# A change to a kernel

A Trainium2 kernel in Tile for eight cores. Each change is traced through the code before it is run; then its result is given, and at the end why.

## The inputs

From the reference program:

~~~python
kernel_name = 'mk_prb_d1_jaxref_r8_948615'
~~~

The reference program's inputs, by name, type and shape, before any split over the cores:

~~~text
L0_attn_x: bfloat16 [8, 512, 128]
L0_attn_Wq: bfloat16 [128, 128]
L0_attn_Wk: bfloat16 [128, 128]
L0_attn_Wv: bfloat16 [128, 128]
L0_ffn_gate_w: bfloat16 [32, 128]
L0_ffn_e_bias: bfloat16 [32]
L0_ffn_up_w: bfloat16 [32, 64, 128]
L0_ffn_down_w: bfloat16 [32, 128, 64]
L0_ffn_shared_up_w: bfloat16 [256, 128]
L0_ffn_shared_down_w: bfloat16 [128, 256]
~~~

## The kernel

This version passes the check below.

~~~python
import math
import numpy as np
import concourse.bass as bass
import concourse.tile as tile
from concourse import mybir
from concourse.masks import make_identity
from concourse.libnrt import (
    PhysicalAddress,
    get_dma_mask_from_physical,
    logical_to_physical_core_id,
)
F32 = mybir.dt.float32
BF16 = mybir.dt.bfloat16
AF = mybir.ActivationFunctionType
ALU = mybir.AluOpType
AX = mybir.AxisListType
ENG = mybir.EngineType
P = 128
NC_ = 4
H = 16
HD = 8
E = 32
NEG = -3.0e38
def input_shard_spec():
    return {"L0_attn_x": (("core_a", "core_b", "hbm"), None, None)}
def _tables():
    p = np.arange(P)
    mask = ((p % 32) // HD)[:, None] == np.arange(4)[None, :]
    theta = 1.0 / 10000.0 ** (np.arange(0, HD, 2, dtype=np.float64) / HD)
    ang = np.arange(8, dtype=np.float64)[:, None] * theta[None, :]
    g = np.concatenate(
        [(np.cos(ang) + np.sin(ang)) ** 2, (np.cos(ang) - np.sin(ang)) ** 2], axis=1
    ) / math.sqrt(HD)
    rope = np.tile(g, (1, H))
    tab = rope.T[:, :, None] * mask[:, None, :]
    return tab.reshape(P, 32).astype(np.float32)
def kernel(tc, ins, outs):
    nc = tc.nc
    x = ins["L0_attn_x"]
    out = outs[0]
    tab_d = nc.inline_tensor(_tables(), name="tabt")
    from contextlib import ExitStack
    with ExitStack() as st:
        cp = st.enter_context(tc.sbuf_pool(name="const", bufs=1))
        wp = st.enter_context(tc.sbuf_pool(name="work", bufs=3))
        pp = st.enter_context(tc.psum_pool(name="ps", bufs=1))
        def T(shape, dt, name):
            return cp.tile(shape, dt, name=name)
        recv = [T([P, 8, P], BF16, f"recv{c}") for c in range(NC_)]
        cc = st.enter_context(
            tc.collective(
                replica_groups=[list(range(8))],
                shared_outs=[r[:] for r in recv],
                sems=NC_,
            )
        )
        xs = T([P, NC_, P], BF16, "xs")
        nc.sync.dma_start(out=xs[:], in_=x[0].rearrange("(p c) d -> p c d", c=NC_))
        nc.scalar.preload_act_table_set("natural_log_exp_and_others")
        wk = T([P, P], BF16, "wk")
        wq = T([P, P], BF16, "wq")
        wv = T([P, P], BF16, "wv")
        nc.scalar.dma_start(out=wk[:], in_=ins["L0_attn_Wk"][:, :])
        nc.sync.dma_start(out=wq[:], in_=ins["L0_attn_Wq"][:, :])
        tab = T([P, 32], F32, "tab")
        nc.scalar.dma_start(out=tab[:], in_=tab_d[:, :])
        up = T([P, 16, P], BF16, "up")
        nc.sync.dma_start(
            out=up[:], in_=ins["L0_ffn_up_w"].rearrange("e i h -> (e i) h").rearrange("(p a) h -> p a h", a=16)
        )
        nc.scalar.dma_start(out=wv[:], in_=ins["L0_attn_Wv"][:, :])
        gw = T([E, P], BF16, "gw")
        nc.sync.dma_start(out=gw[:], in_=ins["L0_ffn_gate_w"][:, :])
        dn = T([P, E, 64], BF16, "dn")
        nc.sync.dma_start(out=dn[:], in_=ins["L0_ffn_down_w"].rearrange("e h i -> h e i"))
        su = T([P, 2, P], BF16, "su")
        nc.sync.dma_start(out=su[:], in_=ins["L0_ffn_shared_up_w"].rearrange("(p b) h -> p b h", b=2))
        identt = T([P, P], BF16, "ident")
        make_identity(nc, identt[:])
        ident = identt[:]
        vaug = T([P, NC_, H, HD + 1], BF16, "vaug")
        nc.gpsimd.memset(vaug[:, :, :, HD : HD + 1], 1.0)
        pid = nc.gpsimd.partition_id()
        rm = T([P, 4], F32, "rm")
        nc.gpsimd.tensor_copy(rm[:], tab[:, bass.ds(pid * 4, 4)])
        eb = T([P, E], BF16, "eb")
        nc.gpsimd.dma_start(
            out=eb[:], in_=ins["L0_ffn_e_bias"].rearrange("(o e) -> o e", o=1).to_broadcast([P, E])
        )
        sd = T([P, 2 * P], BF16, "sd")
        nc.gpsimd.dma_start(out=sd[:], in_=ins["L0_ffn_shared_down_w"][:, :])
        eps = T([P, 1], F32, "eps")
        nc.vector.memset(eps[:], 1e-5)
        lneps = T([P, 1], F32, "lneps")
        nc.vector.memset(lneps[:], 1e-20 / 2.5)
        ones = T([P, P], BF16, "ones")
        nc.vector.memset(ones[:], 1.0)
        def psum(tag, shape, dt, bufs):
            return pp.tile(shape, dt, tag=tag, name=tag, bufs=bufs)
        def tmp_ps(shape, dt):
            return psum("u", shape, dt, 2)
        ms = tc.manual_schedule(engines={ENG.PE, ENG.Activation, ENG.DVE, ENG.Pool})
        ms.__enter__()
        st6 = T([P, NC_, 6], F32, "st6")
        mv = T([P, NC_, 2], F32, "mv")
        lnv = T([P, NC_], F32, "lnv")
        rstd = T([P, NC_], F32, "rstd")
        xn = T([P, NC_, P], BF16, "xn")
        nc.vector.bn_stats(st6[:, 0, :], xs[:, 0, :])
        nc.vector.bn_aggr(mv[:, 0, :], st6[:, 0, :])
        nc.scalar.activation(lnv[:, 0:1], mv[:, 0, 1:2], AF.Ln, bias=eps[:])
        nc.scalar.activation(rstd[:, 0:1], lnv[:, 0:1], AF.Exp, scale=-0.5)
        for c in range(1, NC_):
            nc.vector.bn_stats(st6[:, c, :], xs[:, c, :])
        for c in range(1, NC_):
            nc.vector.bn_aggr(mv[:, c, :], st6[:, c, :])
        nc.scalar.activation(lnv[:, 1:4], mv[:, 1:4, 1], AF.Ln, bias=eps[:])
        nc.scalar.activation(rstd[:, 1:4], lnv[:, 1:4], AF.Exp, scale=-0.5)
        def xn_chunk(eng, c):
            eng.tensor_scalar(
                xn[:, c, :], xs[:, c, :], mv[:, c, 0:1], rstd[:, c : c + 1], ALU.subtract, ALU.mult
            )
        xn_chunk(nc.vector, 0)
        for c in range(1, NC_):
            xn_chunk(nc.gpsimd, c)
        xT_ps = tmp_ps([P, NC_, P], BF16)
        for c in range(NC_):
            nc.tensor.transpose(xT_ps[:, c, :], xs[:, c, :], ident)
        wT_ps = psum("y", [P, 3, P], BF16, 1)
        for j, w in enumerate((wk, wq, wv)):
            nc.tensor.transpose(wT_ps[:, j, :], w[:], ident)
        wT = T([P, 3, P], BF16, "wT")
        nc.scalar.copy(wT[:], wT_ps[:])
        xT = T([P, NC_ * P], BF16, "xT")
        nc.vector.tensor_copy(xT[:], xT_ps[:].rearrange("p c t -> p (c t)"))
        xnT = T([P, NC_ * P], BF16, "xnT")
        KT = T([P, NC_ * P], BF16, "KT")
        QT = T([P, NC_, P], BF16, "QT")
        Qm = [T([P, 4, P], BF16, f"Qm{c}") for c in range(NC_)]
        def chunk_T(c):
            ps = tmp_ps([P, P], BF16)
            nc.tensor.transpose(ps[:], xn[:, c, :], ident)
            dst = xnT[:, c * P : (c + 1) * P]
            if c == 0:
                nc.scalar.copy(dst, ps[:])
            else:
                nc.vector.tensor_copy(dst, ps[:])
        def chunk_proj(c):
            ps = psum("s", [P, 3, P], F32, 2) if c < 2 else tmp_ps([P, 3, P], F32)
            xc = xnT[:, c * P : (c + 1) * P]
            for j in range(2):
                nc.tensor.matmul(ps[:, j, :], wT[:, j, :], xc, start=True, stop=True)
            nc.tensor.matmul(ps[:, 2, :], xc, wT[:, 2, :], start=True, stop=True)
            return ps
        def chunk_evac(c, ps):
            kd = KT[:, c * P : (c + 1) * P]
            if c == 0:
                nc.scalar.copy(kd, ps[:, 0, :])
                for i in range(4):
                    if i < 2:
                        nc.scalar.mul(Qm[0][:, i, :], ps[:, 1, :], rm[:, i : i + 1])
                    else:
                        nc.vector.tensor_scalar(
                            Qm[0][:, i, :], ps[:, 1, :], rm[:, i : i + 1], None, ALU.mult
                        )
            else:
                nc.vector.tensor_copy(kd, ps[:, 0, :])
            nc.vector.tensor_copy(
                vaug[:, c, :, 0:HD], ps[:, 2, :].rearrange("p (h d) -> p h d", d=HD)
            )
            if c:
                nc.vector.tensor_copy(QT[:, c, :], ps[:, 1, :])
                for i in range(4):
                    nc.gpsimd.tensor_scalar(
                        Qm[c][:, i, :], QT[:, c, :], rm[:, i : i + 1], None, ALU.mult
                    )
        units = [(c, kt, jj) for c in range(NC_) for kt in range(NC_) for jj in range(2)]
        NU = len(units)
        s_t = {}
        p_t = {}
        o_t = {}
        tn = [None] * NC_
        def QK(n):
            if n >= NU:
                return
            c, kt, jj = units[n]
            s_t[n] = psum("s", [P, 2, 512], F32, 2)
            for k in range(2):
                j = jj * 2 + k
                nc.tensor.matmul(
                    s_t[n][:, k, :],
                    KT[32 * j : 32 * j + 32, kt * P : (kt + 1) * P],
                    Qm[c][32 * j : 32 * j + 32].rearrange("p i q -> p (i q)"),
                    start=True, stop=True,
                )
        def EXP(n):
            p_t[n] = wp.tile([P, 8, P], BF16, tag="pt", name="pt")
            nc.scalar.activation(
                p_t[n][:].rearrange("p i q -> p (i q)"), s_t[n][:].rearrange("p a b -> p (a b)"), AF.Exp
            )
        def PV(n):
            c, kt, jj = units[n]
            if n % 8 == 0:
                o_t[c] = psum("o", [P, H, HD + 1], F32, 1)
            o_ps = o_t[c]
            for k in range(8):
                h = jj * 8 + k
                nc.tensor.matmul(
                    o_ps[:, h, :], p_t[n][:, k, :], vaug[:, kt, h, :],
                    start=(n % 8 == 0 and k == 0), stop=(n % 8 == 7 and k == 7), skip_group_check=True,
                )
            if n % 8 == 7:
                rd = wp.tile([P, H], F32, tag="rd", name="rd")
                nc.vector.reciprocal(rd[:], o_ps[:, :, HD])
                tn[c] = T([P, H, HD], F32, f"tn{c}")
                nc.vector.tensor_tensor(
                    tn[c][:], o_ps[:, :, 0:HD], rd[:].unsqueeze(2).to_broadcast([P, H, HD]), ALU.mult
                )
        upT = T([P, 18, P], BF16, "upT")
        dnT = T([P, 18, P], BF16, "dnT")
        dflat = dn[:].rearrange("p e i -> p (e i)").rearrange("p (q a) -> p a q", a=16)
        sdv = sd[:].rearrange("p (q b) -> p b q", b=2)
        def wtrans(which, g):
            tp = tmp_ps([P, 6, P], BF16)
            for k in range(6):
                a = g * 6 + k
                if which == 0:
                    src = up[:, a, :] if a < 16 else su[:, a - 16, :]
                else:
                    src = dflat[:, a, :] if a < 16 else sdv[:, a - 16, :]
                nc.tensor.transpose(tp[:, k, :], src, ident)
            nc.vector.tensor_copy((dnT if which else upT)[:, g * 6 : g * 6 + 6, :], tp[:])
        B3 = [P, NC_, E]
        G = NC_ * 8
        gT = T([P, E], BF16, "gT")
        sg = T([P, E], F32, "sg")
        t1 = T(B3, F32, "t1")
        lg = T(B3, F32, "lg")
        en = T(B3, F32, "en")
        sc = T(B3, F32, "sc")
        sq = T(B3, F32, "sq")
        scb = T(B3, F32, "scb")
        mx = T([P, G, 2], F32, "mx")
        sm = T([P, G, 2], F32, "sm")
        gs = T([P, NC_, 8], F32, "gs")
        gsf = gs[:].rearrange("p c g -> p (c g)")
        g2 = T([P, G], F32, "g2")
        top = T([P, NC_, 8], F32, "top")
        rep = T([P, NC_, 8], F32, "rep")
        gm = T([P, NC_, 8], F32, "gm")
        msc = T(B3, F32, "msc")
        etop = T([P, NC_, 8], F32, "etop")
        erep = T(B3, F32, "erep")
        wsel = T(B3, F32, "wsel")
        ws = T([P, NC_], F32, "ws")
        lw = T([P, NC_], F32, "lw")
        wr = T([P, NC_], F32, "wr")
        cm = T(B3, BF16, "cm")
        cm4 = T([P, NC_, E, 4], BF16, "cm4")
        C = T([P, NC_ * P], BF16, "C")
        V = nc.vector
        def r_logits():
            gT_ps = tmp_ps([P, E], BF16)
            nc.tensor.transpose(gT_ps[:], gw[:], ident[0:E, 0:E])
            V.tensor_copy(gT[:], gT_ps[:])
            lg_ps = psum("o", [P, NC_ + 1, E], F32, 1)
            nc.tensor.matmul(lg_ps[:, NC_, :], ones[:], gT[:], start=True, stop=True)
            for c in range(NC_):
                nc.tensor.matmul(lg_ps[:, c, :], xT[:, c * P : (c + 1) * P], gT[:], start=True, stop=True)
            V.tensor_copy(sg[:], lg_ps[:, NC_, :])
            V.tensor_tensor(
                t1[:], sg[:].unsqueeze(1).to_broadcast(B3), mv[:, :, 0].unsqueeze(2).to_broadcast(B3), ALU.mult
            )
            V.tensor_tensor(t1[:], lg_ps[:, 0:NC_, :], t1[:], ALU.subtract)
            V.tensor_tensor(lg[:], t1[:], rstd[:].unsqueeze(2).to_broadcast(B3), ALU.mult)
            V.tensor_scalar(lg[:], lg[:], -80.0, None, ALU.max)
        def r_act():
            nc.scalar.activation(en[:], lg[:], AF.Exp, scale=-1.0)
            nc.scalar.activation(en[:], en[:], AF.Ln, bias=1.0)
            nc.scalar.activation(sc[:], en[:], AF.Exp, scale=-1.0)
            nc.scalar.activation(sq[:], en[:], AF.Exp, scale=-0.5)
        def r1():
            V.tensor_tensor(scb[:], sc[:], eb[:].unsqueeze(1).to_broadcast(B3), ALU.add)
        v4 = scb[:].rearrange("p c (g t w) -> p (c g) t w", t=2, w=2)
        def r2():
            V.tensor_tensor(mx[:], v4[:, :, :, 0], v4[:, :, :, 1], ALU.max)
            V.tensor_tensor(sm[:], v4[:, :, :, 0], v4[:, :, :, 1], ALU.add)
        def r3():
            V.tensor_tensor(gsf, mx[:, :, 0], mx[:, :, 1], ALU.add)
            V.tensor_tensor(g2[:], sm[:, :, 0], sm[:, :, 1], ALU.max)
        def r4():
            V.tensor_tensor(gsf, gsf, g2[:], ALU.max)
        def r5():
            for c in range(NC_):
                V.max(top[:, c, :], gs[:, c, :])
            V.memset(top[:, :, 4:8], NEG)
        def r6():
            for c in range(NC_):
                V.match_replace(rep[:, c, :], top[:, c, :], gs[:, c, :], NEG)
        def r7():
            V.tensor_scalar(gm[:], rep[:], NEG, None, ALU.is_equal)
        def r8():
            V.tensor_tensor(
                msc[:].rearrange("p c (g w) -> p c g w", w=4),
                scb[:].rearrange("p c (g w) -> p c g w", w=4),
                gm[:].unsqueeze(3).to_broadcast([P, NC_, 8, 4]),
                ALU.mult,
            )
        def r9():
            for c in range(NC_):
                V.max(etop[:, c, :], msc[:, c, :])
            V.memset(etop[:, :, 6:8], NEG)
        def r10():
            for c in range(NC_):
                V.match_replace(erep[:, c, :], etop[:, c, :], msc[:, c, :], NEG)
        def r11():
            V.scalar_tensor_tensor(wsel[:], erep[:], NEG, sc[:], ALU.is_equal, ALU.mult)
            V.scalar_tensor_tensor(sq[:], erep[:], NEG, sq[:], ALU.is_equal, ALU.mult)
        def r12():
            V.reduce_sum(ws[:], wsel[:], axis=AX.X)
        def r13():
            nc.scalar.activation(lw[:], ws[:], AF.Ln, scale=1.0 / 2.5, bias=lneps[:])
            nc.scalar.activation(wr[:], lw[:], AF.Exp, scale=-0.5)
        def r14():
            V.tensor_tensor(cm[:], sq[:], wr[:].unsqueeze(2).to_broadcast(B3), ALU.mult)
        def r15():
            V.tensor_copy(cm4[:], cm[:].unsqueeze(3).to_broadcast([P, NC_, E, 4]))
            C_ps = tmp_ps([P, NC_, P], BF16)
            for c in range(NC_):
                nc.tensor.transpose(
                    C_ps[:, c, :], cm4[:, c].rearrange("p e w -> p (e w)"), ident
                )
            V.tensor_copy(C[:], C_ps[:].rearrange("p c t -> p (c t)"))
        y_box = []
        r_box = {}
        def moe_y():
            y_ps = psum("y", [P, NC_, P], F32, 1)
            nc.tensor.matmul(
                y_ps[:].rearrange("p c d -> p (c d)"), ident, xs[:].rearrange("p c d -> p (c d)"),
                start=True, stop=False, skip_group_check=True,
            )
            y_box.append(y_ps)
        def moe_up(a):
            u = tmp_ps([P, 512], F32)
            nc.tensor.matmul(u[:], upT[:, a, :], xnT[:], start=True, stop=True)
            r = wp.tile([P, 512], BF16, tag="r", name="r")
            if a < 16:
                V.scalar_tensor_tensor(r[:], u[:], 0.0, C[:], ALU.max, ALU.mult)
            else:
                V.tensor_scalar(r[:], u[:], 0.0, None, ALU.max)
            h = wp.tile([P, 512], BF16, tag="h", name="h", bufs=5)
            nc.gpsimd.tensor_tensor(h[:], r[:], r[:], ALU.mult)
            r_box[a] = h
        def moe_down(a, last):
            h = r_box[a]
            for c in range(NC_):
                nc.tensor.matmul(
                    y_box[0][:, c, :], h[:, c * P : (c + 1) * P], dnT[:, a, :],
                    start=False, stop=(last and c == NC_ - 1), skip_group_check=True,
                )
        chunk_T(0)
        ps0 = chunk_proj(0)
        chunk_evac(0, ps0)
        r_logits()
        chunk_T(1)
        ps1 = chunk_proj(1)
        chunk_evac(1, ps1)
        QK(0)
        QK(1)
        jobs = [16, 17] + list(range(16))
        ups = {}
        downs = {}
        up_steps = [5, 6] + [8, 9, 10, 11, 12, 13, 15, 16, 17, 18, 20, 21, 22, 23, 25, 26]
        for a, n in zip(jobs, up_steps):
            ups.setdefault(n, []).append(a)
            downs.setdefault(n + 3, []).append(a)
        def chunk(c):
            def f():
                chunk_T(c)
                chunk_evac(c, chunk_proj(c))
            return f
        extras = {
            0: [r_act, chunk(2), r1],
            1: [chunk(3), r2, r3],
            2: [r4, lambda: wtrans(0, 2), r5, r6],
            3: [r7, lambda: wtrans(1, 2), r8, r9],
            4: [r10, lambda: wtrans(0, 0), r11, moe_y],
            5: [r12, lambda: wtrans(1, 0)],
            6: [r13, r14, r15, lambda: wtrans(0, 1)],
            7: [lambda: wtrans(1, 1)],
        }
        for n in range(NU):
            EXP(n)
            QK(n + 2)
            PV(n)
            for f in extras.get(n, []):
                f()
            for a in ups.get(n, []):
                moe_up(a)
            for a in downs.get(n, []):
                moe_down(a, a == jobs[-1])
        mine = []
        for c in range(NC_):
            m = T([P, P], BF16, f"mine{c}")
            V.tensor_tensor(m[:], tn[c][:].rearrange("p h d -> p (h d)"), y_box[0][:, c, :], ALU.add)
            mine.append(m)
        ms.__exit__(None, None, None)
        outv = out.rearrange("r (p c) d -> p r c d", c=NC_)
        for arm in tc.SwitchCoreId([ENG.Pool, ENG.SP], n=512):
            me = arm.logical % 8
            base = arm.logical - me
            phys = [logical_to_physical_core_id(base + r, arm.node_id_4) for r in range(8)]
            assert phys[me] == arm.pa.phys, (phys, me, arm.pa.phys)
            masks = [get_dma_mask_from_physical(phys[r], phys[0]) for r in range(8)]
            if me:
                pa = PhysicalAddress.from_phys(phys[0], node_id=arm.node_id_4)
                for c in range(NC_):
                    cc.remote_dma(
                        recv[c][:, me, :], mine[c][:], remote_sem=cc.sems[c],
                        pid=pa.pnc, routing_id=pa.rid, dma_engine_mask=masks[me],
                    )
            else:
                cc.wait_entry_barrier(synchronizes=[r[:] for r in recv])
                for c in range(NC_):
                    nc.sync.dma_start(out=outv[:, 0, c, :], in_=mine[c][:])
                    cc.wait_inc(
                        cc.sems[c], sum(bin(masks[r]).count("1") for r in range(1, 8)), acquire=[recv[c][:]]
                    )
                    nc.sync.dma_start(out=outv[:, 1:, c, :], in_=recv[c][:, 1:, :])
~~~

## The check

Each version is built for the chip and then run in the instruction-level simulator with its race detector on. The run must end, and the outputs must be finite and agree with the reference within bounds. A version can fail by a data race, a semaphore race, a deadlock, NaN or inf, wrong values, a read of memory that it has not written, or a refusal by the build. The simulator fills memory that was never written with NaN and refuses most reads of bytes that still belong to an earlier tile. Tile gives a tile its slot at its first write; tiles of one tag take their slots in the order in which the code first writes them, while other ready work may be reordered; a deadlock over slots is found when the kernel is built.

## Change 1, to the kernel above

~~~diff
--- before.py
+++ after.py
@@ -1,4 +1,5 @@
 import math
+import ml_dtypes
 import numpy as np
 import concourse.bass as bass
 import concourse.tile as tile
@@ -25,20 +26,22 @@
     return {"L0_attn_x": (("core_a", "core_b", "hbm"), None, None)}
 def _tables():
     p = np.arange(P)
-    mask = ((p % 32) // HD)[:, None] == np.arange(4)[None, :]
+    mask = ((p % 64) // HD)[:, None] == np.arange(8)[None, :]
     theta = 1.0 / 10000.0 ** (np.arange(0, HD, 2, dtype=np.float64) / HD)
     ang = np.arange(8, dtype=np.float64)[:, None] * theta[None, :]
     g = np.concatenate(
         [(np.cos(ang) + np.sin(ang)) ** 2, (np.cos(ang) - np.sin(ang)) ** 2], axis=1
     ) / math.sqrt(HD)
-    rope = np.tile(g, (1, H))
-    tab = rope.T[:, :, None] * mask[:, None, :]
-    return tab.reshape(P, 32).astype(np.float32)
+    rope = np.tile(g, (1, H)).T
+    tab = np.concatenate([rope[:, :, None], rope[:, :, None] * mask[:, None, :]], axis=2)
+    return tab.reshape(P, 72).astype(np.float32), np.repeat(mask, P, axis=1).astype(ml_dtypes.bfloat16)
 def kernel(tc, ins, outs):
     nc = tc.nc
     x = ins["L0_attn_x"]
     out = outs[0]
-    tab_d = nc.inline_tensor(_tables(), name="tabt")
+    tab_np, mask_np = _tables()
+    tab_d = nc.inline_tensor(tab_np, name="tabt")
+    mask_d = nc.inline_tensor(mask_np, name="maskt")
     from contextlib import ExitStack
     with ExitStack() as st:
         cp = st.enter_context(tc.sbuf_pool(name="const", bufs=1))
@@ -62,27 +65,29 @@
         wv = T([P, P], BF16, "wv")
         nc.scalar.dma_start(out=wk[:], in_=ins["L0_attn_Wk"][:, :])
         nc.sync.dma_start(out=wq[:], in_=ins["L0_attn_Wq"][:, :])
-        tab = T([P, 32], F32, "tab")
+        tab = T([P, 72], F32, "tab")
         nc.scalar.dma_start(out=tab[:], in_=tab_d[:, :])
+        nc.sync.dma_start(out=wv[:], in_=ins["L0_attn_Wv"][:, :])
+        gw = T([E, P], BF16, "gw")
+        nc.scalar.dma_start(out=gw[:], in_=ins["L0_ffn_gate_w"][:, :])
+        mask = T([P, 8, P], BF16, "mask")
+        nc.scalar.dma_start(out=mask[:], in_=mask_d.rearrange("p (i q) -> p i q", i=8))
         up = T([P, 16, P], BF16, "up")
         nc.sync.dma_start(
             out=up[:], in_=ins["L0_ffn_up_w"].rearrange("e i h -> (e i) h").rearrange("(p a) h -> p a h", a=16)
         )
-        nc.scalar.dma_start(out=wv[:], in_=ins["L0_attn_Wv"][:, :])
-        gw = T([E, P], BF16, "gw")
-        nc.sync.dma_start(out=gw[:], in_=ins["L0_ffn_gate_w"][:, :])
+        su = T([P, 2, P], BF16, "su")
+        nc.sync.dma_start(out=su[:], in_=ins["L0_ffn_shared_up_w"].rearrange("(p b) h -> p b h", b=2))
         dn = T([P, E, 64], BF16, "dn")
         nc.sync.dma_start(out=dn[:], in_=ins["L0_ffn_down_w"].rearrange("e h i -> h e i"))
-        su = T([P, 2, P], BF16, "su")
-        nc.sync.dma_start(out=su[:], in_=ins["L0_ffn_shared_up_w"].rearrange("(p b) h -> p b h", b=2))
         identt = T([P, P], BF16, "ident")
         make_identity(nc, identt[:])
         ident = identt[:]
         vaug = T([P, NC_, H, HD + 1], BF16, "vaug")
         nc.gpsimd.memset(vaug[:, :, :, HD : HD + 1], 1.0)
         pid = nc.gpsimd.partition_id()
-        rm = T([P, 4], F32, "rm")
-        nc.gpsimd.tensor_copy(rm[:], tab[:, bass.ds(pid * 4, 4)])
+        rm = T([P, 9], F32, "rm")
+        nc.gpsimd.tensor_copy(rm[:], tab[:, bass.ds(pid * 9, 9)])
         eb = T([P, E], BF16, "eb")
         nc.gpsimd.dma_start(
             out=eb[:], in_=ins["L0_ffn_e_bias"].rearrange("(o e) -> o e", o=1).to_broadcast([P, E])
@@ -110,33 +115,29 @@
         nc.vector.bn_aggr(mv[:, 0, :], st6[:, 0, :])
         nc.scalar.activation(lnv[:, 0:1], mv[:, 0, 1:2], AF.Ln, bias=eps[:])
         nc.scalar.activation(rstd[:, 0:1], lnv[:, 0:1], AF.Exp, scale=-0.5)
-        for c in range(1, NC_):
+        def xn_chunk(c):
+            nc.vector.tensor_scalar(
+                xn[:, c, :], xs[:, c, :], mv[:, c, 0:1], rstd[:, c : c + 1], ALU.subtract, ALU.mult
+            )
+        for c in (1, 2):
             nc.vector.bn_stats(st6[:, c, :], xs[:, c, :])
-        for c in range(1, NC_):
-            nc.vector.bn_aggr(mv[:, c, :], st6[:, c, :])
-        nc.scalar.activation(lnv[:, 1:4], mv[:, 1:4, 1], AF.Ln, bias=eps[:])
-        nc.scalar.activation(rstd[:, 1:4], lnv[:, 1:4], AF.Exp, scale=-0.5)
-        def xn_chunk(eng, c):
-            eng.tensor_scalar(
-                xn[:, c, :], xs[:, c, :], mv[:, c, 0:1], rstd[:, c : c + 1], ALU.subtract, ALU.mult
-            )
-        xn_chunk(nc.vector, 0)
-        for c in range(1, NC_):
-            xn_chunk(nc.gpsimd, c)
+        xn_chunk(0)
         xT_ps = tmp_ps([P, NC_, P], BF16)
         for c in range(NC_):
             nc.tensor.transpose(xT_ps[:, c, :], xs[:, c, :], ident)
         wT_ps = psum("y", [P, 3, P], BF16, 1)
-        for j, w in enumerate((wk, wq, wv)):
+        wT = T([P, 3, P], BF16, "wT")
+        for j, w in enumerate((wk, wq)):
             nc.tensor.transpose(wT_ps[:, j, :], w[:], ident)
-        wT = T([P, 3, P], BF16, "wT")
-        nc.scalar.copy(wT[:], wT_ps[:])
+        nc.vector.tensor_copy(wT[:, 0:2, :], wT_ps[:, 0:2, :])
+        nc.vector.bn_stats(st6[:, 3, :], xs[:, 3, :])
+        for c in range(1, NC_):
+            nc.vector.bn_aggr(mv[:, c, :], st6[:, c, :])
         xT = T([P, NC_ * P], BF16, "xT")
-        nc.vector.tensor_copy(xT[:], xT_ps[:].rearrange("p c t -> p (c t)"))
         xnT = T([P, NC_ * P], BF16, "xnT")
         KT = T([P, NC_ * P], BF16, "KT")
         QT = T([P, NC_, P], BF16, "QT")
-        Qm = [T([P, 4, P], BF16, f"Qm{c}") for c in range(NC_)]
+        Qm = [T([P, 8, P], BF16, f"Qm{c}") for c in range(NC_)]
         def chunk_T(c):
             ps = tmp_ps([P, P], BF16)
             nc.tensor.transpose(ps[:], xn[:, c, :], ident)
@@ -145,35 +146,36 @@
                 nc.scalar.copy(dst, ps[:])
             else:
                 nc.vector.tensor_copy(dst, ps[:])
-        def chunk_proj(c):
-            ps = psum("s", [P, 3, P], F32, 2) if c < 2 else tmp_ps([P, 3, P], F32)
+        def chunk_proj(c, js=(0, 1, 2), ps=None):
+            if ps is None:
+                ps = psum("s", [P, 3, P], F32, 2) if c < 2 else tmp_ps([P, 3, P], F32)
             xc = xnT[:, c * P : (c + 1) * P]
-            for j in range(2):
-                nc.tensor.matmul(ps[:, j, :], wT[:, j, :], xc, start=True, stop=True)
-            nc.tensor.matmul(ps[:, 2, :], xc, wT[:, 2, :], start=True, stop=True)
+            for j in js:
+                if j < 2:
+                    nc.tensor.matmul(ps[:, j, :], wT[:, j, :], xc, start=True, stop=True)
+                else:
+                    nc.tensor.matmul(ps[:, 2, :], xc, wT[:, 2, :], start=True, stop=True)
             return ps
-        def chunk_evac(c, ps):
+        def evac_k(eng, c, ps):
             kd = KT[:, c * P : (c + 1) * P]
-            if c == 0:
-                nc.scalar.copy(kd, ps[:, 0, :])
-                for i in range(4):
-                    if i < 2:
-                        nc.scalar.mul(Qm[0][:, i, :], ps[:, 1, :], rm[:, i : i + 1])
-                    else:
-                        nc.vector.tensor_scalar(
-                            Qm[0][:, i, :], ps[:, 1, :], rm[:, i : i + 1], None, ALU.mult
-                        )
+            if eng is nc.scalar:
+                eng.copy(kd, ps[:, 0, :])
             else:
-                nc.vector.tensor_copy(kd, ps[:, 0, :])
+                eng.tensor_copy(kd, ps[:, 0, :])
+        def evac_v(c, ps):
             nc.vector.tensor_copy(
                 vaug[:, c, :, 0:HD], ps[:, 2, :].rearrange("p (h d) -> p h d", d=HD)
             )
-            if c:
-                nc.vector.tensor_copy(QT[:, c, :], ps[:, 1, :])
-                for i in range(4):
-                    nc.gpsimd.tensor_scalar(
-                        Qm[c][:, i, :], QT[:, c, :], rm[:, i : i + 1], None, ALU.mult
-                    )
+        def evac_q(c, ps):
+            nc.vector.tensor_scalar(QT[:, c, :], ps[:, 1, :], rm[:, 0:1], None, ALU.mult)
+        def masks(c, lo, hi):
+            n = hi - lo
+            nc.vector.tensor_tensor(
+                Qm[c][:, lo:hi, :],
+                QT[:, c, :].unsqueeze(1).to_broadcast([P, n, P]),
+                mask[:, lo:hi, :],
+                ALU.mult,
+            )
         units = [(c, kt, jj) for c in range(NC_) for kt in range(NC_) for jj in range(2)]
         NU = len(units)
         s_t = {}
@@ -186,11 +188,10 @@
             c, kt, jj = units[n]
             s_t[n] = psum("s", [P, 2, 512], F32, 2)
             for k in range(2):
-                j = jj * 2 + k
                 nc.tensor.matmul(
                     s_t[n][:, k, :],
-                    KT[32 * j : 32 * j + 32, kt * P : (kt + 1) * P],
-                    Qm[c][32 * j : 32 * j + 32].rearrange("p i q -> p (i q)"),
+                    KT[64 * k : 64 * k + 64, kt * P : (kt + 1) * P],
+                    Qm[c][64 * k : 64 * k + 64, 4 * jj : 4 * jj + 4].rearrange("p i q -> p (i q)"),
                     start=True, stop=True,
                 )
         def EXP(n):
@@ -204,7 +205,7 @@
                 o_t[c] = psum("o", [P, H, HD + 1], F32, 1)
             o_ps = o_t[c]
             for k in range(8):
-                h = jj * 8 + k
+                h = 8 * (k // 4) + 4 * jj + k % 4
                 nc.tensor.matmul(
                     o_ps[:, h, :], p_t[n][:, k, :], vaug[:, kt, h, :],
                     start=(n % 8 == 0 and k == 0), stop=(n % 8 == 7 and k == 7), skip_group_check=True,
@@ -263,7 +264,7 @@
             gT_ps = tmp_ps([P, E], BF16)
             nc.tensor.transpose(gT_ps[:], gw[:], ident[0:E, 0:E])
             V.tensor_copy(gT[:], gT_ps[:])
-            lg_ps = psum("o", [P, NC_ + 1, E], F32, 1)
+            lg_ps = tmp_ps([P, NC_ + 1, E], F32)
             nc.tensor.matmul(lg_ps[:, NC_, :], ones[:], gT[:], start=True, stop=True)
             for c in range(NC_):
                 nc.tensor.matmul(lg_ps[:, c, :], xT[:, c * P : (c + 1) * P], gT[:], start=True, stop=True)
@@ -359,14 +360,32 @@
                     start=False, stop=(last and c == NC_ - 1), skip_group_check=True,
                 )
         chunk_T(0)
-        ps0 = chunk_proj(0)
-        chunk_evac(0, ps0)
-        r_logits()
+        nc.scalar.activation(lnv[:, 1:4], mv[:, 1:4, 1], AF.Ln, bias=eps[:])
+        nc.scalar.activation(rstd[:, 1:4], lnv[:, 1:4], AF.Exp, scale=-0.5)
+        ps0 = chunk_proj(0, (0, 1))
+        evac_k(nc.scalar, 0, ps0)
+        for i in range(4):
+            if i < 2:
+                nc.scalar.mul(Qm[0][:, i, :], ps0[:, 1, :], rm[:, 1 + i : 2 + i])
+            else:
+                nc.vector.tensor_scalar(
+                    Qm[0][:, i, :], ps0[:, 1, :], rm[:, 1 + i : 2 + i], None, ALU.mult
+                )
+        QK(0)
+        evac_q(0, ps0)
+        masks(0, 4, 8)
+        xn_chunk(1)
+        nc.tensor.transpose(wT_ps[:, 2, :], wv[:], ident)
+        nc.vector.tensor_copy(wT[:, 2, :], wT_ps[:, 2, :])
         chunk_T(1)
+        chunk_proj(0, (2,), ps0)
+        evac_v(0, ps0)
+        QK(1)
         ps1 = chunk_proj(1)
-        chunk_evac(1, ps1)
-        QK(0)
-        QK(1)
+        evac_k(nc.vector, 1, ps1)
+        evac_v(1, ps1)
+        nc.vector.tensor_copy(xT[:], xT_ps[:].rearrange("p c t -> p (c t)"))
+        evac_q(1, ps1)
         jobs = [16, 17] + list(range(16))
         ups = {}
         downs = {}
@@ -376,18 +395,25 @@
             downs.setdefault(n + 3, []).append(a)
         def chunk(c):
             def f():
+                xn_chunk(c)
                 chunk_T(c)
-                chunk_evac(c, chunk_proj(c))
+                ps = chunk_proj(c)
+                evac_k(nc.vector, c, ps)
+                evac_v(c, ps)
+                evac_q(c, ps)
             return f
         extras = {
-            0: [r_act, chunk(2), r1],
-            1: [chunk(3), r2, r3],
-            2: [r4, lambda: wtrans(0, 2), r5, r6],
-            3: [r7, lambda: wtrans(1, 2), r8, r9],
-            4: [r10, lambda: wtrans(0, 0), r11, moe_y],
-            5: [r12, lambda: wtrans(1, 0)],
-            6: [r13, r14, r15, lambda: wtrans(0, 1)],
-            7: [lambda: wtrans(1, 1)],
+            0: [chunk(2), r_logits],
+            1: [chunk(3), r_act, r1],
+            2: [r2, r3, lambda: wtrans(0, 2), r4, r5, r6, r7],
+            3: [lambda: wtrans(0, 0), r8, r9, r10],
+            4: [r11, r12, r13, lambda: masks(1, 0, 4), r14, r15],
+            5: [lambda: wtrans(1, 2), moe_y, lambda: masks(1, 4, 8)],
+            6: [lambda: wtrans(1, 0)],
+            7: [lambda: wtrans(0, 1)],
+            9: [lambda: wtrans(1, 1)],
+            10: [lambda: masks(2, 0, 8)],
+            17: [lambda: masks(3, 0, 8)],
         }
         for n in range(NU):
             EXP(n)
~~~

### Trace

1. The diff in order.
- Host tables: `mask` becomes 128x8, `tab` 128x72, plus a bf16 128x1024 mask.
- Loads: `tab` is [P, 72], `mask` [P, 8, P] is new, and `wv`, `gw`, `su` change queue or position.
- `rm` is [P, 9], read at `bass.ds(pid * 9, 9)`.
- Layernorm: `xn_chunk` moves to VectorE and is called chunk by chunk; the Ln/Exp for chunks 1-3 moves later.
- `wT` is filled in two parts from `wT_ps` (tag y); the `xT_ps` copy (tag u) moves later.
- `Qm` doubles to [P, 8, P]. `chunk_proj` takes `js` and `ps`, evacuation is split, and `masks` is new.
- `QK` uses two 64-row blocks; `PV` has a new head index.
- `lg_ps` moves from tag o to tag u.
- Prologue: QK(0) comes before the V projection of chunk 0, and ps1 (tag s) comes after QK(1).
- `extras` is re-timed.

2. Tables. `g` is 8x8, so `np.tile(g, (1, H)).T` is [128, 8]. The concatenation gives [128, 8, 9], which is 72 columns. Core 7 reads columns 63..71, inside 72. `rm[:, 0]` is the rope factor and `rm[:, 1+i]` is rope times mask i. `np.repeat(mask, P, axis=1)` lays out i outside and q inside, matching `"p (i q) -> p i q"`. The layouts agree.

3. Head index. Partition p holds head p//8. Block k covers partitions 64k..64k+63, heads 8k..8k+7, and `Qm[:, i]` keeps head 8k+i. Unit jj takes i = 4jj..4jj+3, so column k'=4k+i' of `p_t` is head 8k+4jj+i'. `h = 8 * (k // 4) + 4 * jj + k % 4` gives, for jj=1, k=5: 8+4+1=13; the matmul used block 1 and i=5, head 13. Across jj=0 and 1 all 16 heads occur once per kt. PV keeps one start per c at n%8==0, k==0, so the accumulation group is as before.

4. Do the two row tiles share a bank? `s_t[n][:, k, :]` is 512 fp32, 2 KiB, one bank per k. The Trainium skill's PSUM page names two row tiles writing one bank as a collision; here the blocks at rows 0 and 64 write different banks. Both operands of a matmul start at the same partition, 0 or 64.

5. PSUM space. Tag s is 2x2 banks, u 2x1, o 1, y 1: eight. `lg_ps` is 5x32x4 = 640 bytes, so u stays one bank each. This fills PSUM exactly.

6. Can tag u lock? `xT_ps` now stays live until the `xT` copy after `evac_v(1)`. First writes are xT_ps, chunk_T(0), chunk_T(1), then chunk(2). With xT_ps in one slot, chunk_T(0) takes the other, and it is released by `nc.scalar.copy(dst, ps[:])`. chunk_T(1) needs one free slot. Would it be forced to xT_ps's slot by rotation? That would be a cycle: the `xT` copy stands behind `evac_v(1)` on VectorE, which needs chunk_T(1). Slots are handed out at first write from a pool of free ones, so chunk_T(1) takes the slot that chunk_T(0) left. After `xT` is copied both slots serve chunk(2), `gT_ps` and `lg_ps`, whose evacuations come in code order.

7. Can tag s lock? First writes: ps0, s_t[0], s_t[1], ps1, s_t[2]. ps0 and s_t[0] take both slots. s_t[1] needs one of them back: ps0 ends with `evac_v(0, ps0)`, which precedes QK(1) and needs only the late `wv` transpose, chunk_T(1) and the V matmul, all earlier on TensorE. ps1 then needs a second release, that of s_t[0], whose reader EXP(0) stands later in the code than ps1. Is EXP(0) held by ps1? ScalarE's order is chunk_T(0)'s copy, Ln, Exp, K copy, two muls, then EXP(0); it needs only QK(0) and a fresh `pt` slot. So EXP(0) runs while TensorE waits at ps1. QK(2) next needs s_t[1] (EXP(1), dependent on QK(1)) or ps1 (its VectorE evacuations). No edge leads back.

8. Engine order before this. VectorE: bn work, xn_chunk(0), the `wT[:, 0:2]` copy, bn_aggr, Qm[0][2..3], evac_q(0), masks, xn_chunk(1), the `wT[:, 2]` copy, chunk_T(1)'s copy, evac_v(0). ScalarE's `rstd[:, 1:4]` needs the bn_aggr results, which precede xn_chunk(1). TensorE runs the `wv` transpose before chunk_T(1). Each wait points backwards.

9. Writers before readers. QK(0) reads Qm[0][:, 0:4], written by two muls and two tensor_scalars; QK(1) reads 4:8, written by `masks(0, 4, 8)` from QT[0], written by evac_q. QK(2) needs KT chunk 1: evac_k(1) is earlier. QK(4) is issued at n=2, after chunk(2) at n=0; QK(6) at n=4, after chunk(3) at n=1. QK(8) at n=6 reads Qm[1][:, 0:4], set at n=4; QK(9) at n=7 reads 4:8, set at n=5. QK(16) at n=14 follows masks at 10; QK(24) at n=22 follows masks at 17.

10. Router and MoE. r_logits runs at n=0 after the `xT` copy with all of mv and rstd written; r_act and r1 at 1, r2..r7 at 2, r8..r10 at 3, r11..r15 at 4. Job 16 runs at 5 with upT[12..17] from `wtrans(0, 2)` at 2; its down at 8 has dnT from 5 and y from 5. Job 0 at 8 has upT from 3 and C from 4; its down at 11 has dnT from 6. Job 6 at 15 has upT[6..11] from 7; its down at 18 has dnT from 9. Tag h holds at most four live tiles of five.

11. Late use of `ps0` and `wT_ps`. The V matmul writes ps0's bank after the readers of columns 0 and 1, and ScalarE and VectorE both read that bank; Tile orders same-bank pairs of engines. Its start flag clears bits, not data, per the skill's PSUM page. `moe_y` takes y only at n=5, after the `wT[:, 2]` copy.

12. The name `masks`. The function `masks` is later rebound to a list in the SwitchCoreId arm, within the same scope. All lambdas using it run in the loop before that, so the rebinding is harmless.

13. New operands. `masks` is a VectorE tensor_tensor on two SBUF bf16 inputs at partition 0, one a stride-0 broadcast. evac_q reads PSUM with a [P, 1] scalar in SBUF. SBUF grows by about 6 KiB per partition on a small total. `mask_d.rearrange` is called on the inline tensor itself; the printed lines show no conflict with it.

14. No fault survives. The riskiest new access is ps1's slot in tag s, closed by ScalarE reaching EXP(0) with only QK(0) before it; next is xT_ps's long hold of a u slot, closed by the slot that chunk_T(0) frees. The expectation is a pass, with a build-time slot deadlock as the remaining risk.

Verdict before the run: it passes the check (chance of passing: 82 in 100).

### Result

The version passed the check.

## Why change 1 passed

A near version deadlocked:

~~~text
concourse.bass_interp.DeadlockException: Deadlock detected!
Tile o_280 (needed by I-281, InstMatmult from kernel.py::268) is waiting for a slot of tag 'o' (without tag= or offset=, a tile's tag is its name) of pool 'ps' (bufs=1); all of that tag's slots are held by o_257.
If the tiles on a line above must be live at the same time, raise bufs= for their tag or give some of them another tag.
Core 0, ins I-282, InstMatmult from kernel.py::270 deadlocked waiting for instruction I-281, InstMatmult from kernel.py::268 to start in instruction I-282
[cut]
~~~

From that version to this one:

~~~diff
--- before.py
+++ after.py
@@ -265,5 +265,5 @@
             nc.tensor.transpose(gT_ps[:], gw[:], ident[0:E, 0:E])
             V.tensor_copy(gT[:], gT_ps[:])
-            lg_ps = psum("o", [P, NC_ + 1, E], F32, 1)
+            lg_ps = tmp_ps([P, NC_ + 1, E], F32)
             nc.tensor.matmul(lg_ps[:, NC_, :], ones[:], gT[:], start=True, stop=True)
             for c in range(NC_):
~~~

The place that could most easily have broken is the move of `r_logits` into `extras[0]`. Before the change it ran before `QK(0)`. Now it runs after `PV(0)`, whose first write takes the single slot of tag `o` for `o_t[0]`. That tile is needed until `PV(7)` has accumulated into it and `nc.vector.reciprocal` and the `tn[c]` product have read it.

The near version's `lg_ps = psum("o", [P, NC_ + 1, E], F32, 1)` asks for that slot in trip 0. The message says o_280, needed by I-281, waits while o_257 holds all of tag `o`; Line 268 is the first matmul into `lg_ps`, so o_280 is `lg_ps`; the only tile of tag `o` written before it is `o_t[0]`, so o_257 is `o_t[0]`. TensorE keeps its written order, so `PV(1)` to `PV(7)`, which would end the hold, stand behind the logits matmuls: a cycle.

`lg_ps = tmp_ps([P, NC_ + 1, E], F32)` puts the tile on tag `u`, with two slots. By then `nc.vector.tensor_copy(xT[:], ...)` has been issued, and the other `u` tiles of trip 0 are read out by earlier VectorE instructions, so a slot comes free.

The old kernel could use `o` because its logits were written and read before `PV(0)`. The rule, from the message and the stated slot rule, is that a one-slot tag admits a second tile only after the first is released. The deadlock is found while building, so nothing reaches a chip.

The trace in hindsight. The forecast was right. Step 6 decided it, by following tag `u` through `gT_ps` and `lg_ps`; step 1 had noted the move from `o`. No step traces why `o` would have locked, and that is the danger the near run shows.

Step 7 is false in "needs only the late `wv` transpose, chunk_T(1) and the V matmul": the V matmul also needs VectorE's `wT[:, 2, :]` copy, which step 8 lists.

Step 14 is false in "with only QK(0) before it": step 7 itself puts a copy, Ln, Exp, the K copy and two muls ahead of EXP(0) on ScalarE.

The pass settles the open slot doubts over `xT_ps` and `ps1`, and the doubt over `mask_d.rearrange`.

To carry over. When a change moves a block later in a manually ordered kernel, check each one-slot PSUM tag it uses for a tile that is still live at the new place and whose last use stands behind the block on the same engine.
